# A change to a kernel

A Trainium2 kernel in raw Bass. Each change is traced through the code before it is run; then its result is given, and at the end why.

## The kernel

This version passes the check below. Parts that the changes do not touch are left out, as marked.

~~~python
from contextlib import ExitStack
import numpy as np
import concourse.bass as bass
from concourse import mybir
F32 = mybir.dt.float32
BF16 = mybir.dt.bfloat16
ALU = mybir.AluOpType
ACT = mybir.ActivationFunctionType
AX_X = mybir.AxisListType.X
B, H, W, C = 8, 16, 16, 64
BH, J = 2, 4
HW = H * W
POS = J * HW
NT = 2 * POS
P = 128
E1 = 128
NS = H
TOK = B * W
# ... lines 19 to 21 left out
BANK = 512
GEPS = 1e-5
GC = 0.044715
GS = float(np.sqrt(2.0 / np.pi))
# ... lines 26 to 39 stand in the diff
    return at
NCONST = _const_layout()
# ... lines 42 to 44 left out
    for name, width in (("conv_bias", 2), ("conv_gamma", 2), ("conv_beta", 2), ("conv_alpha", 1), ("wk", P), ("wv", P),
                        ("wq", P), ("gates", 6), ("mats_e", 3 * C), ("w1_0", E1), ("attn_q", P),
                        ("attn_k", P), ("attn_v", P), ("scan_w", 3 * P), ("scan_b", 3), ("out_w", P), ("out_b", 1),
                        ("ln_gamma", 1), ("ln_beta", 1)):
# ... lines 49 to 52 left out
def conv_attn_scan_kernel(nc, xs_d, band_d, const_d, param_d, out_d):
    ctx = ExitStack()
    with ctx:
        def sb(name, shape):
            return ctx.enter_context(nc.sbuf_tensor(name, shape, F32))
        sems = {}
        def sem(name):
            if name not in sems:
                sems[name] = ctx.enter_context(nc.semaphore(name))
            return sems[name]
        ps = ctx.enter_context(nc.psum_tensor("ps", [P, 8, BANK], F32))
# ... lines 64 to 66 left out
        def cst(name, rows=P):
            a, b = CONST_COLS[name]
            return const[0:rows, a:b]
        def par(name):
            a, b = PARAM_COLS[name]
            return param[:, a:b]
        ident = cst("ident")
# ... lines 74 to 87 left out
        conv_cols, mem_cols, att_cols = carve(arena_conv), carve(arena_mem), carve(arena_att)
# ... lines 89 to 92 left out
        inv512 = sb("inv512", [P, P])
        gst = sb("gst", [P, 4, 256])
        xpad = conv_cols(2, B, C + 2)
# ... lines 96 to 106 left out
        nsm = sb("nsm", [P, 8, J])
        kraw = sb("kraw", [P, POS])
# ... lines 109 to 119 stand in the diff
        eta_e = sb("eta_e", [P, NS * 8])
# ... lines 121 to 160 stand in the diff
        w10m = sb("w10m", [P, E1])
        w11m = sb("w11m", [P, E1])
# ... lines 163 to 171 left out
        rs = att_cols(P)
        attx = (qraw, qt)
# ... lines 174 to 179 stand in the diff
        mem_again, att_again, conv_again = carve(arena_mem), carve(arena_att), carve(arena_conv)
        lam = mem_again(B * ROW)
# ... lines 182 to 186 left out
        fb = conv_again(HW * (B + 1))
# ... lines 188 to 194 stand in the diff
        og = uf
# ... lines 196 to 226 left out
        def _(pool):
# ... lines 228 to 277 stand in the diff
            separators(lam, H)
# ... lines 279 to 294 left out
            def both_along_h(n):
                cols = slice(2 * n * ROW, 2 * (n + 1) * ROW)
# ... lines 297 to 310 left out
        def _(act):
# ... lines 312 to 320 left out
            for m in range(2):
                act.activation(relu_p[:, m, :], ps[:, m, :], ACT.Relu, bias=csm[:, 5, m:m + 1],
                               scale=csm[:, 4, m:m + 1]).then_inc(sem("relu"), 1)
                act.activation(relu_n[:, m, :], ps[:, m, :], ACT.Relu, bias=csm[:, 7, m:m + 1],
                               scale=csm[:, 6, m:m + 1]).then_inc(sem("relu"), 1)
            act.wait_ge(sem("x1_tp"), 1)
            for n in (1, 0):
                if n == 0:
                    act.wait_ge(sem("bn_part"), 2)
                act.activation(xc[:, n * BANK:(n + 1) * BANK], ps[:, 2 + n, :], ACT.Copy).then_inc(sem("x1_ready"), 1)
            act.wait_ge(sem("nvar"), 1)
            act.activation(nsm[:, 2, :], nsm[:, 1, :], ACT.Sqrt, bias=cst("eps")).then_inc(sem("nstd"), 1)
            act.preload_act_table_set("gelu_apprx_tanh_and_others")
            act.wait_ge(sem("gate_done"), 1)
            act.activation(gates[:, :], psf[0:6, 0:POS], ACT.Tanh, scale=0.5).then_inc(sem("gate_sig"), 1)
            act.wait_ge(sem("kq_done"), 1)
            act.activation(sq[:, :, :], ps[:, 2:4, :], ACT.Square).then_inc(sem("kq_sq"), 1)
            act.preload_act_table_set("sqrt_and_others")
            act.activation(kraw[:, :], psf[:, 2 * BANK:4 * BANK], ACT.Copy).then_inc(sem("kraw"), 1)
            act.wait_ge(sem("kq_sum"), 1)
# ... lines 341 to 390 stand in the diff
                for n in range(4):
                    act.wait_ge(sem("zf_done"), 4 * i + n + 1)
                    act.activation(uf[:, n * BANK:(n + 1) * BANK], ps[:, UP_BANKS[i][n], :], ACT.Gelu_apprx_tanh).then_inc(sem("uf_ready"), 1)
                if i == 0:
                    act.wait_ge(sem("wm_tp"), 2)
                    act.activation(w11m[:, :], ps[:, 6, 0:E1], ACT.Copy).then_inc(sem("wm_ready"), 1)
            act.wait_ge(sem("nvar"), 2)
            act.activation(nsm[:, 2, :], nsm[:, 1, :], ACT.Sqrt, bias=cst("eps")).then_inc(sem("nstd"), 1)
            act.wait_ge(sem("pool_set"), POOL_SET["kv"])
            act.wait_ge(sem("aqkv_done"), 3)
            act.activation(vpad[:, :, 3:3 + H, 3:3 + W], bhw(psf[:, 4 * BANK:6 * BANK], J), ACT.Copy).then_inc(sem("av_ready"), 1)
            dph_scale = float((C // NHD) ** -0.5)
            for half, (first, end) in enumerate(EXP_PARTS):
                act.wait_ge(sem("sub_ready"), half + 1)
                act.activation(ex[:, first * P:end * P], att[:, first:end, :].rearrange("p k n -> p (k n)"), ACT.Exp,
                               scale=dph_scale).then_inc(sem("exp_done"), 1)
# ... lines 407 to 419 left out
            act.wait_ge(sem("pool_set"), POOL_SET["scan"])
# ... lines 421 to 453 left out
        def _(dve):
            linked = [0]
            def link(ins):
                linked[0] += 1
                ins.then_inc(sem("dve_link"), 1)
                dve.wait_ge(sem("dve_link"), linked[0])
# ... lines 460 to 468 left out
            dve.wait_ge(sem("pool_set"), POOL_SET["xpad"])
# ... lines 470 to 505 left out
            def group_norm(n):
# ... lines 507 to 529 left out
                dve.tensor_tensor(nsm[:, 1, :], nsm[:, 1, :], nsm[:, 3, :], ALU.subtract).then_inc(sem("nvar"), 1)
                dve.wait_ge(sem("nstd"), n + 1)
                link(dve.reciprocal(nsm[:, 5, :], nsm[:, 2, :]))
                for j in range(J):
# ... lines 534 to 544 stand in the diff
               .then_inc(sem("vals"), 1)
            dve.wait_ge(sem("kq_norm"), 1)
            link(dve.tensor_scalar(k_inv[:, :], k_inv[:, :], 1e-12, None, ALU.max))
# ... lines 548 to 554 stand in the diff
                s = slice(64 * b2, 64 * b2 + 64)
                last = dve.tensor_tensor(kbd[:, :].rearrange("p (t j g w) -> p g t j w", t=NS, j=J, g=BH)[s, b2],
                                         kraw[s, :].rearrange("p (j t w) -> p t j w", j=J, t=NS),
                                         psf[s, 2 * BANK:4 * BANK].rearrange("p (j t w) -> p t j w", j=J, t=NS), ALU.mult)
            last.then_inc(sem("kbd_ready"), 1)
            dve.wait_ge(sem("coef_ps"), 1)
            for i, buf in ((0, eta_e), (1, keep_e)):
                dve.tensor_copy(buf[:, :].rearrange("p (t j g) -> p g j t", t=NS, j=J),
                                ps[:, 1, 128 * i:128 * i + 128].rearrange("p (g j t) -> p g j t", g=BH, j=J))
# ... lines 564 to 649 stand in the diff
            dve.wait_ge(sem("w11_new"), NS + 1)
            dve.wait_ge(sem("w20_new"), NS + 1)
# ... lines 652 to 660 stand in the diff
            dve.tensor_tensor(hf[:, :], psf[:, 4 * BANK:6 * BANK], qt[:, :], ALU.add).then_inc(sem("hf_ready"), 1)
            dve.wait_ge(sem("hf_ready"), 1)
            link(dve.tensor_tensor(xh[:, :], xc[:, :], hf[:, :], ALU.add))
# ... lines 664 to 666 left out
            dve.tensor_scalar(wout[0:C, :], par("out_w")[0:C, 0:C], par("ln_gamma")[0:C], None, ALU.mult).then_inc(sem("wout"), 1)
            dve.wait_ge(sem("pool_set"), POOL_SET["kv"] - 1)
            dve.wait_ge(sem("aqkv_done"), 1)
            dve.tensor_copy(kpad[:, :, 3:3 + H, 3:3 + W], bhw(psf[:, 2 * BANK:4 * BANK], J)).then_inc(sem("ak_ready"), 1)
# ... lines 671 to 725 left out
            dve.tensor_copy(cm[:, 0:C], cst("center"))
# ... lines 727 to 774 left out
        def _(pe):
# ... lines 776 to 778 left out
            pe.wait_ge(sem("pool_set"), POOL_SET["zero"])
            keep_warm(0, 7)
            pe.wait_ge(sem("pool_set"), POOL_SET["inv512"])
# ... lines 782 to 838 left out
            def turn_all(at, src):
                for i in range(2 * J):
                    mm = pe.transpose(psf[:, at * BANK + i * P:at * BANK + (i + 1) * P], src[:, i * P:(i + 1) * P], ident)
# ... lines 842 to 844 left out
            project(6, par("wv"), xn).then_inc(sem("v_done"), 1)
# ... lines 846 to 856 left out
            for j in range(J):
                mm = pe.matmul(ps[:, 1, 384:384 + NS], cst("tok_sel", 6)[:, j * P:(j + 1) * P], vals[:, j * NS:(j + 1) * NS],
                               start=(j == 0), stop=(j == J - 1))
            mm.then_inc(sem("coef_ps"), 1)
            pe.wait_ge(sem("kq_sq"), 2)
            pe.wait_ge(sem("kq_norm"), 1)
            square_sums(2 * J * BH).then_inc(sem("kq_sum"), 1)
# ... lines 864 to 965 stand in the diff
            pe.wait_ge(sem("q_spread"), 1)
# ... lines 967 to 969 left out
            def up(w, src, i):
                for n in range(4):
                    bh, half = n // 2, n % 2
# ... lines 973 to 976 left out
            def down(w, bank, i):
                for n in range(4):
                    bh, half = n // 2, n % 2
                    pe.wait_ge(sem("uf_ready"), 4 * i + n + 1)
                    mm = pe.matmul(ps[64 * bh:64 * bh + 64, bank + half, :], w, uf[:, n * BANK:(n + 1) * BANK], start=True, stop=True)
# ... lines 982 to 987 stand in the diff
            down(wme[:, 0, :], 4, 0)
# ... lines 989 to 997 left out
            project(2, par("attn_k"), xn, 1).then_inc(sem("aqkv_done"), 1)
            project(0, par("attn_q"), xn).then_inc(sem("aqkv_done"), 1)
            project(4, par("attn_v"), xn).then_inc(sem("aqkv_done"), 1)
            for n in range(NK):
# ... lines 1002 to 1004 left out
                for half in range(2):
                    for i in range(J):
                        mm = pe.matmul(psf[32 * i:32 * i + 32, 2 * BANK + n * P:2 * BANK + (n + 1) * P],
# ... lines 1008 to 1081 left out
            for q in range(2):
                for b in range(B):
                    i = q * B + b
                    mm = pe.matmul(psf[:, i * P:(i + 1) * P], tot[:, (2 * b + q) * P:(2 * b + q + 1) * P], cm[:, :], start=True, stop=True)
                    if b % 4 == 3:
                        mm.then_inc(sem("out_mm"), 1)
def _constants():
    c = np.zeros((P, NCONST), np.float32)
    def put(name, value):
        a, b = CONST_COLS[name]
        v = np.asarray(value, np.float32).reshape(-1, b - a)
# ... lines 1093 to 1100 stand in the diff
    put("dup64", i[:, None] % 64 == i[None] % 64)
    ch = 2 * (i // 4) + i % 2
# ... lines 1103 to 1109 stand in the diff
        half[3 * b2 + 2, 0, b2] = 1
        half[3 * b2 + 1, 1, b2] = 1
        for j in range(J):
            tok[3 * b2, j, j, b2] = 1
# ... lines 1114 to 1119 left out
    for half in range(2):
# ... lines 1121 to 1141 left out
    def put(name, value):
        a, b = PARAM_COLS[name]
        blk[:, a:b] = np.asarray(value).reshape(P, b - a)
    def rows16(v):
        return np.repeat(np.asarray(v).reshape(2, 8), 16, axis=1).T
# ... lines 1147 to 1178 left out
~~~

## The check

Each version is built for the chip and then run in the instruction-level simulator with its race detector on. The run must end, and the outputs must be finite and agree with the reference within bounds. A version can fail by a data race, a semaphore race, a deadlock, NaN or inf, wrong values, a read of memory that it has not written, or a refusal by the build. The simulator fills memory that was never written with NaN and refuses most reads of bytes that still belong to an earlier tile. The race detector takes semaphore waits and drains, with what follows from them, as order. Queue order serves between TensorE's matmuls and transposes, except in the row-tile case below; on another engine it does not order a compute instruction's write after an earlier compute instruction's read, whatever the distance. It also counts as data races, when nothing orders them, two engines on one PSUM bank and 32-partition quadrant, reads included; two matmuls from different row tiles of one tiling mode into one bank and quadrant; and two Pool instructions in which different Q7 cores both read or both write the same 16 partitions, the cores being counted from each operand's start partition. A wait on an engine's compute instruction covers its earlier compute instructions. Most reads of SBUF or PSUM bytes last written under another tensor's name are refused, padding included.

## Change 1, to the kernel above

~~~diff
--- before.py
+++ after.py
@@ -26,14 +26,15 @@
 EXP_PARTS = ((0, 4), (4, NK))
 NORM_BANK = (7, 7, 5)
 UP_BANKS = ((0, 1, 3, 7), (0, 1, 2, 3))
-POOL_SET = {"zero": 1, "inv512": 2, "xpad": 3, "bd": 10, "kv": 12, "scan": 16}
+POOL_SET = {"zero": 1, "inv512": 2, "xpad": 3, "bd": 5, "kv": 7, "scan": 11}
+MOMENTUM = ((0, BANK // 2), (0, 0), (2, BANK // 2), (2, 0))
 GRAD_SCALE = 2.0 / (W * C)
 MAX_LR = 0.1
 CONST_COLS = {}
 def _const_layout():
     at = 0
-    for name, width in (("ident", P), ("twice", P), ("own_half", P), ("pair_half", P), ("sum16", P), ("ones64", P), ("dup64", P),
-                        ("center", C), ("center_t", P), ("block_j", J), ("half_sel", 2 * P), ("tok_sel", J * P), ("gate_scale", 2),
+    for name, width in (("ident", P), ("pair_half", P), ("sum16", P), ("ones64", P), ("dup64", P),
+                        ("center", C), ("center_t", P), ("half_sel", 2 * P), ("tok_sel", J * P), ("gate_scale", 2),
                         ("eps", 1), ("head_sum", 2 * 32)):
         CONST_COLS[name] = (at, at + width)
         at += width
@@ -109,11 +110,11 @@
         qraw = sb("qraw", [P, POS])
         nrm = sb("nrm", [P, POS])
         qt = sb("qt", [P, POS])
-        kbd = sb("kbd", [P, NS * TOK])
-        vbd = sb("vbd", [P, NS * TOK])
+        k_all = sb("kbd", [P, (NS + 1) * TOK])
+        kbd = k_all[:, 0:NS * TOK]
+        k_now = sb("k_now", [P, P])
+        v_neg = sb("v_neg", [P, NS * TOK])
         silu_ex = sb("silu_ex", [P, NT])
-        k_now = sb("k_now", [P, P])
-        k_tok = sb("k_tok", [P, P])
         gates = sb("gates", [6, POS])
         gsum = sb("gsum", [6, J * NS])
         vals = sb("vals", [6, J * NS])
@@ -121,40 +122,33 @@
         keep_e = sb("keep_e", [P, NS * 8])
         eta_d = sb("eta_d", [P, NS * J])
         keep_d = sb("keep_d", [P, NS * J])
-        keep_now = sb("keep_now", [P, 12])
         lrn = sb("lrn", [P, NS])
-        lrh = sb("lrh", [P, NS])
         we = mem_cols(3, 8 * C)
         w10 = mem_cols(J * E1)
         wd = mem_cols(3, J * E1)
         qe = mem_cols(3, 8 * C)
         q10 = mem_cols(J * E1)
+        tok_lr = mem_cols(4, P)
+        tok_raw = mem_cols(4, P)
+        dz0_tok = mem_cols(P)
+        dh_tok = mem_cols(P)
+        mem_cols(BANK + 2 * P)
         zero = sb("zero", [P, BANK])
         zero_bf = zero[:, 0:BANK // 2].bitcast(BF16)
         act_u = sb("act_u", [P, 2, P])
         z_sq = sb("z_sq", [P, 2, P])
-        z_cp = sb("z_cp", [P, 2, P])
         z_y = sb("z_y", [P, 2, P])
-        z_t = sb("z_t", [P, 2, P])
-        z_t2 = sb("z_t2", [P, 2, P])
-        z_s1 = sb("z_s1", [P, 2, P])
-        z_s2 = sb("z_s2", [P, 2, P])
         z_g = sb("z_g", [P, 2, P])
+        z_e = sb("z_e", [P, 2, P])
+        z_f = sb("z_f", [P, 2, P])
+        z_p = sb("z_p", [P, 2, P])
+        z_t0 = sb("z_t0", [P, 2, P])
         h1bd = sb("h1bd", [P, P])
-        h1mv = sb("h1mv", [P, P])
-        h1_tok = sb("h1_tok", [P, P])
-        spread_now = sb("spread_now", [P, J])
         k_inv = sb("k_inv", [P, 2 * J * BH])
         q_inv = sb("q_inv", [P, 2 * J * BH])
         rbd = sb("rbd", [P, P])
         dhbd = sb("dhbd", [P, P])
         dz1 = sb("dz1", [P, P])
-        u_tok = sb("u_tok", [P, 2, P])
-        dz_tok = sb("dz_tok", [P, 3, P])
-        k_fbd = mem_cols(BANK)
-        h1_fbd = mem_cols(BANK)
-        r_fbd = mem_cols(BANK)
-        dh_fbd = mem_cols(BANK)
         wme = sb("wme", [P, 3, C])
         wms = sb("wms", [P, 3, C])
         w11s = sb("w11s", [P, 2, C])
@@ -174,6 +168,12 @@
         ex = silu_ex[:, 0:NK * P]
         acc = hf
         prod = (prod2[:, 0], prod2[:, 1], uf[:, 0:POS], uf[:, POS:2 * POS])
+        def momentum(m, pairs=slice(0, 2)):
+            bank, col = MOMENTUM[m]
+            return ps[:, bank + pairs.start:bank + pairs.stop, col:col + BANK // 2]
+        def two_banks(buf):
+            return buf.rearrange("p (b n) -> p b n", b=2)
+        th1 = ps[:, 4, P:2 * P]
         def acc_half(i):
             return slice(i * POS // 2, (i + 1) * POS // 2)
         ROW = W * (H + 1)
@@ -188,7 +188,7 @@
         rb = sb("rb", [P, HW * (B + 1)])
         tot = conv_again(NT)
         xrow = mem_again(2, J, P)
-        sig_i = vbd
+        sig_i = v_neg
         silu = silu_ex
         rest = kbd
         forget_neg = sb("forget_neg", [P, 1])
@@ -228,50 +228,47 @@
             pool.memset(zero[:, :], 0.0).then_inc(sem("pool_set"), 1)
             pool.memset(inv512[:, :], 1.0 / 512.0).then_inc(sem("pool_set"), 1)
             pool.memset(xpad[:, :, :, :], 0.0).then_inc(sem("pool_set"), 1)
-            pool.memset(kbd[:, :], 0.0).then_inc(sem("pool_set"), 1)
-            pool.memset(vbd[:, :], 0.0).then_inc(sem("pool_set"), 1)
-            pool.memset(h1bd[:, :], 0.0).then_inc(sem("pool_set"), 1)
-            pool.memset(rbd[:, :], 0.0).then_inc(sem("pool_set"), 1)
-            pool.memset(dhbd[:, :], 0.0).then_inc(sem("pool_set"), 1)
-            pool.memset(r_fbd[:, :], 0.0).then_inc(sem("pool_set"), 1)
-            pool.memset(u_tok[:, 1, :], 0.0).then_inc(sem("pool_set"), 1)
+            pool.memset(k_all[:, :], 0.0).then_inc(sem("pool_set"), 1)
+            pool.memset(v_neg[:, :], 0.0).then_inc(sem("pool_set"), 1)
             pool.memset(kpad[:, :, :, :], 0.0).then_inc(sem("pool_set"), 1)
             pool.memset(vpad[:, :, :, :], 0.0).then_inc(sem("pool_set"), 1)
             pool.wait_ge(sem("const_in"), 16)
-            pool.wait_ge(sem("coef_ready"), 1)
+            pool.sem_inc(sem("pool_past"), 1)
             with pool.Fori(0, NS) as t:
-                pool.wait_ge(sem("g10"), t + 1)
-                pool.wait_ge(sem("coef_ready"), 1)
-                pool.tensor_copy(k_now[:, :], kbd[:, bass.ts(t, P)]).then_inc(sem("k_now"), 1)
-                pool.tensor_copy(keep_now[:, 0:8], keep_e[:, bass.ts(t, 8)]).then_inc(sem("keep_now"), 1)
-                pool.tensor_copy(keep_now[:, 8:12], keep_d[:, bass.ts(t, J)]).then_inc(sem("keep_now"), 1)
-                pool.tensor_tensor(spread_now[:, :], cst("block_j"), lrh[:, bass.ds(t, 1)].broadcast_to([P, J]),
-                                   ALU.mult).then_inc(sem("keep_now"), 1)
-                pool.wait_ge(sem("keep_now"), 3 * t + 3)
-                def kept_part(m, new, done):
+                def kept_part(m, new):
                     pool.wait_ge(sem(new), t + 1)
+                    pool.sem_inc(sem("pool_past"), 1)
                     pool.tensor_tensor(qe[:, m, :].rearrange("p (b d) -> p b d", b=8),
                                        we[:, m, :].rearrange("p (b d) -> p b d", b=8),
-                                       keep_now[:, 0:8].unsqueeze(2).broadcast_to([P, 8, C]),
-                                       ALU.mult).then_inc(sem(done), 1)
-                kept_part(1, "w11_new", "q_11")
-                kept_part(0, "w20_new", "q_20")
-                pool.wait_ge(sem("h1_ready"), t + 1)
-                pool.wait_ge(sem("v_ready"), 2)
-                pool.tensor_tensor(h1mv[:, :], h1bd[:, :], vbd[:, bass.ts(t, P)], ALU.subtract).then_inc(sem("h1mv"), 1)
-                pool.wait_ge(sem("k_tok"), t + 1)
-                pool.tensor_tensor(k_fbd[:, :].rearrange("p (j n) -> p j n", j=J),
-                                   k_tok[:, :].unsqueeze(1).broadcast_to([P, J, P]),
-                                   spread_now[:, :].unsqueeze(2).broadcast_to([P, J, P]), ALU.mult).then_inc(sem("k_fbd"), 1)
-                kept_part(2, "w21_new", "q_21")
-                pool.wait_ge(sem("w10_new"), t + 1)
+                                       keep_e[:, bass.ts(t, 8)].unsqueeze(2).broadcast_to([P, 8, C]),
+                                       ALU.mult).then_inc(sem("kept_" + new), 1)
+                def slope_factor(i, squared, ready, done):
+                    pool.wait_ge(sem(squared), t + 1)
+                    pool.sem_inc(sem("pool_past"), 1)
+                    pool.tensor_scalar(z_e[:, i, :], z_sq[:, i, :], 6.0 * GC * GS, 2.0 * GS, ALU.mult, ALU.add).then_inc(sem("pool_link"), 1)
+                    pool.wait_ge(sem(ready), t + 1)
+                    pool.wait_ge(sem("pool_link"), 5 * t + 3 * i + 1)
+                    pool.tensor_tensor(z_f[:, i, :], z_e[:, i, :], act_u[:, i, :], ALU.mult).then_inc(sem("pool_link"), 1)
+                    pool.wait_ge(sem("pool_link"), 5 * t + 3 * i + 2)
+                    pool.sem_inc(sem("pool_past"), 1)
+                    pool.tensor_scalar(z_g[:, i, :], z_f[:, i, :], -1.0, None, ALU.add).then_inc(sem(done), 1)
+                kept_part(1, "w11_new")
+                pool.wait_ge(sem("w10_new"), 2 * t + 2)
+                pool.sem_inc(sem("pool_past"), 1)
                 pool.tensor_tensor(q10[:, :].rearrange("p (j e) -> p j e", j=J), w10[:, :].rearrange("p (j e) -> p j e", j=J),
-                                   keep_now[:, 8:12].unsqueeze(2).broadcast_to([P, J, E1]),
-                                   ALU.mult).then_inc(sem("q_10"), 1)
-                pool.wait_ge(sem("h1_tok"), t + 1)
-                pool.tensor_tensor(h1_fbd[:, :].rearrange("p (j n) -> p j n", j=J),
-                                   h1_tok[:, :].unsqueeze(1).broadcast_to([P, J, P]),
-                                   spread_now[:, :].unsqueeze(2).broadcast_to([P, J, P]), ALU.mult).then_inc(sem("h1_fbd"), 1)
+                                   keep_d[:, bass.ts(t, J)].unsqueeze(2).broadcast_to([P, J, E1]),
+                                   ALU.mult).then_inc(sem("kept_w10_new"), 1)
+                slope_factor(0, "z0_sq", "u0_ready", "factor0")
+                pool.wait_ge(sem("tanh0"), t + 1)
+                pool.sem_inc(sem("pool_past"), 1)
+                pool.tensor_scalar(z_t0[:, 1, :], z_t0[:, 0, :], -1.0, None, ALU.add).then_inc(sem("pool_link"), 1)
+                pool.wait_ge(sem("factor0"), t + 1)
+                pool.wait_ge(sem("pool_link"), 5 * t + 3)
+                pool.tensor_tensor(z_p[:, 0, :], z_t0[:, 1, :], z_g[:, 0, :], ALU.mult).then_inc(sem("slope0"), 1)
+                pool.wait_ge(sem("slope0"), t + 1)
+                slope_factor(1, "z1_sq", "u1_ready", "factor1")
+                kept_part(0, "w20_new")
+                kept_part(2, "w21_new")
             def separators(buf, length):
                 pool.memset(buf[:, :].rearrange("p (n s) -> p n s", s=length + 1)[:, :, 0], 0.0).then_inc(sem("pool_set"), 1)
             pool.wait_ge(sem("hf_done"), 2)
@@ -341,50 +338,50 @@
             act.activation(k_inv[:, :], ps[:, 0, 0:2 * J * BH], ACT.Sqrt).then_inc(sem("kq_norm"), 1)
             act.wait_ge(sem("kq_done"), 2)
             act.activation(sq[:, :, :], ps[:, 4:6, :], ACT.Square).then_inc(sem("kq_sq"), 1)
-            act.wait_ge(sem("pool_set"), POOL_SET["bd"] - 2)
+            act.wait_ge(sem("pool_set"), POOL_SET["bd"])
             act.wait_ge(sem("v_done"), 1)
             for b2 in range(BH):
-                act.activation(vbd[:, :].rearrange("p (t j g w) -> p g t j w", t=NS, j=J, g=BH)[64 * b2:64 * b2 + 64, b2],
+                act.activation(v_neg[:, :].rearrange("p (t j g w) -> p g t j w", t=NS, j=J, g=BH)[64 * b2:64 * b2 + 64, b2],
                                psf[64 * b2:64 * b2 + 64, 6 * BANK:8 * BANK].rearrange("p (j t w) -> p t j w", j=J, t=NS),
-                               ACT.Copy).then_inc(sem("v_ready"), 1)
+                               ACT.Copy, scale=-1.0).then_inc(sem("v_ready"), 1)
             act.activation(qraw[:, :], psf[:, 4 * BANK:6 * BANK], ACT.Copy).then_inc(sem("qraw"), 1)
             act.wait_ge(sem("kq_sum"), 2)
             act.activation(q_inv[:, :], ps[:, 0, 2 * J * BH:4 * J * BH], ACT.Sqrt).then_inc(sem("kq_norm"), 1)
             act.preload_act_table_set("gelu_apprx_tanh_and_others")
+            act.wait_ge(sem("kbd_ready"), 1)
+            act.activation(k_now[:, :], k_all[:, 0:P], ACT.Copy).then_inc(sem("k_now"), 1)
             with act.Fori(0, NS) as t:
-                def hidden(i, done, ready, kept):
+                def hidden(i, done, ready, squared):
                     act.wait_ge(sem(done), t + 1)
                     act.activation(act_u[:, i, :], ps[:, 4, P * i:P * i + P], ACT.Gelu_apprx_tanh).then_inc(sem(ready), 1)
-                    act.activation(z_sq[:, i, :], ps[:, 4, P * i:P * i + P], ACT.Square)
-                    act.activation(z_cp[:, i, :], ps[:, 4, P * i:P * i + P], ACT.Copy).then_inc(sem(kept), 1)
-                def tanh(i, y, th):
+                    act.activation(z_sq[:, i, :], ps[:, 4, P * i:P * i + P], ACT.Square).then_inc(sem(squared), 1)
+                def tanh(i, out, y, th):
                     act.wait_ge(sem(y), t + 1)
-                    act.activation(z_t[:, i, :], z_y[:, i, :], ACT.Tanh, scale=GS * GC).then_inc(sem(th), 1)
-                def tanh_sq(i, th, t2):
-                    act.wait_ge(sem(th), t + 1)
-                    act.activation(z_t2[:, i, :], z_t[:, i, :], ACT.Square).then_inc(sem(t2), 1)
-                def turned(m, bank, tp, cp):
+                    act.activation(out, z_y[:, i, :], ACT.Tanh, scale=GS * GC).then_inc(sem(th), 1)
+                def turned(m, tp, cp, scale=1.0):
                     act.wait_ge(sem(tp), t + 1)
-                    act.activation(wd[:, m, :], ps[:, bank, :], ACT.Copy).then_inc(sem(cp), 1)
-                def token_rows(out, bank, col, tp, done):
-                    act.wait_ge(sem(tp), t + 1)
-                    act.activation(out, ps[:, bank, col:col + P], ACT.Copy).then_inc(sem(done), 1)
-                hidden(0, "z0_done", "u0_ready", "z0_kept")
-                turned(1, 7, "w11_tp", "w11_d")
-                token_rows(k_tok[:, :], 6, 0, "k_tp", "k_tok")
-                token_rows(u_tok[:, 0, :], 7, P, "u0_tp", "u0_tok")
-                tanh(0, "y0", "tanh0")
-                tanh_sq(0, "tanh0", "t2_0")
-                hidden(1, "z1_done", "u1_ready", "z1_kept")
-                turned(2, 6, "w21_tp", "w21_d")
-                token_rows(h1_tok[:, :], 7, 0, "h1_tp", "h1_tok")
-                tanh(1, "y1", "tanh1")
-                tanh_sq(1, "tanh1", "t2_1")
-                token_rows(u_tok[:, 1, :], 7, P, "u1_tp", "u1_tok")
-                turned(0, 6, "w20_tp", "w20_d")
-                act.wait_ge(sem("dz1_tp"), t + 1)
-                act.activation(dz_tok[:, 1:3, :], ps[:, 6, 2 * P:4 * P].rearrange("p (s n) -> p s n", s=2), ACT.Copy)\
-                   .then_inc(sem("dz1_tok"), 1)
+                    act.activation(wd[:, m, :], ps[:, 6, :], ACT.Copy, scale=scale).then_inc(sem(cp), 1)
+                def evicted(out, bank, col, done, ready):
+                    act.wait_ge(sem(done), t + 1)
+                    act.activation(out, ps[:, bank, col:col + P], ACT.Copy).then_inc(sem(ready), 1)
+                hidden(0, "z0_done", "u0_ready", "z0_sq")
+                turned(1, "w11_tp", "w11_d")
+                tanh(0, z_t0[:, 0, :], "y0", "tanh0")
+                evicted(h1bd[:, :], 5, 0, "h1_ps", "h1_ready")
+                turned(2, "w21_tp", "w21_d", -0.5)
+                hidden(1, "z1_done", "u1_ready", "z1_sq")
+                evicted(rbd[:, :], 5, P, "h2_ps", "r_ready")
+                tanh(1, th1, "y1", "tanh1")
+                act.wait_ge(sem("lr_tp"), t + 1)
+                act.activation(tok_lr[:, :, :], ps[:, 7, :].rearrange("p (s n) -> p s n", s=4), ACT.Copy,
+                               scale=lrn[:, bass.ds(t, 1)]).then_inc(sem("tok_lr"), 1)
+                turned(0, "w20_tp", "w20_d", -0.5)
+                evicted(dhbd[:, :], 4, 3 * P, "dh1_ps", "dh1_ready")
+                act.wait_ge(sem("raw_tp"), t + 1)
+                act.activation(tok_raw[:, 0:3, :], ps[:, 7, 0:3 * P].rearrange("p (s n) -> p s n", s=3), ACT.Copy)\
+                   .then_inc(sem("tok_raw"), 1)
+                evicted(dh_tok[:, :], 6, 0, "dh1_tp", "dh_tok")
+                act.activation(k_now[:, :], k_all[:, bass.ds(t * P + P, P)], ACT.Copy).then_inc(sem("k_now"), 1)
             act.wait_ge(sem("wm_tp"), 1)
             act.activation(w10m[:, :], ps[:, 6, 0:E1], ACT.Copy, scale=1.0 / B).then_inc(sem("wm_ready"), 1)
             for i in range(2):
@@ -534,11 +531,11 @@
                     dve.tensor_scalar(xn[:, j * HW:(j + 1) * HW], xc[:, j * HW:(j + 1) * HW], nsm[:, 0, j:j + 1],
                                       nsm[:, 5, j:j + 1], ALU.subtract, ALU.mult).then_inc(sem("xn_ready"), 1)
             group_norm(0)
-            for m, new, buf in ((0, "w20_new", we), (1, "w11_new", we), (2, "q_21", qe)):
-                dve.tensor_copy(buf[:, m, :].rearrange("p (b d) -> p b d", b=8),
-                                par("mats_e")[:, m * C:(m + 1) * C].unsqueeze(1).broadcast_to([P, 8, C])).then_inc(sem(new), 1)
-            dve.tensor_copy(w10[:, :].rearrange("p (j e) -> p j e", j=J), par("w1_0").unsqueeze(1).broadcast_to([P, J, E1]))\
-               .then_inc(sem("w10_new"), 1)
+            for m, new in ((1, "w11_new"), (0, "w20_new"), (2, "w21_new")):
+                dve.tensor_copy(qe[:, m, :].rearrange("p (b d) -> p b d", b=8),
+                                par("mats_e")[:, m * C:(m + 1) * C].unsqueeze(1).broadcast_to([P, 8, C])).then_inc(sem("kept_" + new), 1)
+            dve.tensor_copy(q10[:, :].rearrange("p (j e) -> p j e", j=J), par("w1_0").unsqueeze(1).broadcast_to([P, J, E1]))\
+               .then_inc(sem("kept_w10_new"), 1)
             dve.wait_ge(sem("gate_sig"), 1)
             link(dve.tensor_reduce(gsum[:, :], gates[:, :].rearrange("p (n w) -> p n w", w=W), AX_X, ALU.add))
             dve.tensor_scalar(vals[:, :], gsum[:, :], cst("gate_scale", 6)[:, 0:1], cst("gate_scale", 6)[:, 1:2], ALU.mult, ALU.add)\
@@ -548,7 +545,7 @@
             link(dve.reciprocal(k_inv[:, :], k_inv[:, :]))
             dve.tensor_copy(nrm[:, :].rearrange("p (n c) -> p n c", c=C),
                             k_inv[:, :].unsqueeze(2).broadcast_to([P, 2 * J * BH, C])).then_inc(sem("k_spread"), 1)
-            dve.wait_ge(sem("pool_set"), POOL_SET["bd"] - 2)
+            dve.wait_ge(sem("pool_set"), POOL_SET["bd"])
             dve.wait_ge(sem("kraw"), 1)
             dve.wait_ge(sem("inv_tp"), 1)
             for b2 in range(BH):
@@ -564,86 +561,64 @@
             for i, buf in ((0, eta_d), (1, keep_d)):
                 dve.tensor_copy(buf[:, :].rearrange("p (t j) -> p j t", t=NS),
                                 ps[:, 1, 256 + 64 * i:320 + 64 * i].rearrange("p (j t) -> p j t", j=J))
-            dve.tensor_copy(lrn[:, :], ps[:, 1, 384:384 + NS])
-            dve.tensor_scalar(lrh[:, :], ps[:, 1, 384:384 + NS], 0.5, None, ALU.mult).then_inc(sem("coef_ready"), 1)
+            dve.tensor_copy(lrn[:, :], ps[:, 1, 384:384 + NS]).then_inc(sem("coef_ready"), 1)
             dve.wait_ge(sem("kq_norm"), 2)
             link(dve.tensor_scalar(q_inv[:, :], q_inv[:, :], 1e-12, None, ALU.max))
             link(dve.reciprocal(q_inv[:, :], q_inv[:, :]))
             dve.tensor_copy(hf[:, :].rearrange("p (n c) -> p n c", c=C),
                             q_inv[:, :].unsqueeze(2).broadcast_to([P, 2 * J * BH, C])).then_inc(sem("q_spread"), 1)
-            dve.wait_ge(sem("m_zero"), 3)
-            dve.wait_ge(sem("g10"), 1)
             dve.wait_ge(sem("coef_ready"), 1)
+            for grad in ("g10", "g21", "g11", "g20"):
+                dve.wait_ge(sem(grad), 1)
+            def updated(m, new, grad, count):
+                dve.wait_ge(sem(grad), count)
+                dve.wait_ge(sem("kept_" + new), count)
+                dve.tensor_tensor(two_banks(we[:, m, :]), momentum(m), two_banks(qe[:, m, :]), ALU.add).then_inc(sem(new), 1)
+            def updated_w10(half, count):
+                dve.wait_ge(sem("g10"), count)
+                dve.wait_ge(sem("kept_w10_new"), count)
+                cols = slice(half * BANK // 2, (half + 1) * BANK // 2)
+                dve.tensor_tensor(w10[:, cols], momentum(3, slice(half, half + 1)), q10[:, cols], ALU.add).then_inc(sem("w10_new"), 1)
             with dve.Fori(0, NS) as t:
                 def mom_scale(m):
+                    v = momentum(m)
                     if m < 3:
-                        v = ps[:, m, :].rearrange("p (b d) -> p b d", b=8)
-                        dve.tensor_tensor(v, v, eta_e[:, bass.ts(t, 8)].unsqueeze(2).broadcast_to([P, 8, C]), ALU.mult)\
-                           .then_inc(sem("scaled"), 1)
+                        v = v.rearrange("p b (i d) -> p b i d", d=C)
+                        eta = eta_e[:, bass.ts(t, 8)].rearrange("p (b i) -> p b i", b=2).unsqueeze(3).broadcast_to([P, 2, 4, C])
                     else:
-                        v = ps[:, 3, :].rearrange("p (j e) -> p j e", j=J)
-                        dve.tensor_tensor(v, v, eta_d[:, bass.ts(t, J)].unsqueeze(2).broadcast_to([P, J, E1]), ALU.mult)\
-                           .then_inc(sem("scaled"), 1)
-                def arg(i, kept, y):
-                    dve.wait_ge(sem(kept), t + 1)
-                    dve.scalar_tensor_tensor(z_y[:, i, :], z_sq[:, i, :], 1.0 / GC, z_cp[:, i, :], ALU.add, ALU.mult)\
+                        v = v.rearrange("p b (i e) -> p b i e", e=E1)
+                        eta = eta_d[:, bass.ts(t, J)].rearrange("p (b i) -> p b i", b=2).unsqueeze(3).broadcast_to([P, 2, 2, E1])
+                    dve.tensor_tensor(v, v, eta, ALU.mult).then_inc(sem("scaled"), 1)
+                def arg(i, squared, y):
+                    dve.wait_ge(sem(squared), t + 1)
+                    dve.scalar_tensor_tensor(z_y[:, i, :], z_sq[:, i, :], 1.0 / GC, ps[:, 4, P * i:P * i + P], ALU.add, ALU.mult)\
                        .then_inc(sem(y), 1)
-                def slope_1(i, t2):
-                    dve.wait_ge(sem(t2), t + 1)
-                    dve.scalar_tensor_tensor(z_s1[:, i, :], z_t2[:, i, :], -1.0, z_cp[:, i, :], ALU.add, ALU.mult).then_inc(sem("slope"), 1)
-                def slope_2(i):
-                    dve.wait_ge(sem("slope"), 6 * t + 3 * i + 1)
-                    dve.scalar_tensor_tensor(z_s2[:, i, :], z_sq[:, i, :], 1.0 / (3.0 * GC), z_s1[:, i, :], ALU.add, ALU.mult)\
-                       .then_inc(sem("slope"), 1)
-                def slope_3(i):
-                    dve.wait_ge(sem("slope"), 6 * t + 3 * i + 2)
-                    dve.scalar_tensor_tensor(z_g[:, i, :], z_s2[:, i, :], -3.0 * GC * GS, z_t[:, i, :], ALU.mult, ALU.add)\
-                       .then_inc(sem("slope"), 1)
-                def by_pair(out, col, tp, done, scale):
-                    dve.wait_ge(sem(tp), t + 1)
-                    dve.scalar_tensor_tensor(out[:, :].rearrange("p (j n) -> p j n", j=J),
-                                             ps[:, 7, col:col + P].unsqueeze(1).broadcast_to([P, J, P]), scale,
-                                             cst("block_j").unsqueeze(2).broadcast_to([P, J, P]), ALU.mult, ALU.mult)\
-                       .then_inc(sem(done), 1)
-                def updated(m, grad, q, done):
-                    dve.wait_ge(sem(grad), t + (1 if m < 3 else 2))
-                    dve.wait_ge(sem(q), t + 1)
-                    if m < 3:
-                        dve.tensor_tensor(we[:, m, :], ps[:, m, :], qe[:, m, :], ALU.add).then_inc(sem(done), 1)
-                    else:
-                        dve.tensor_tensor(w10[:, :], ps[:, 3, :], q10[:, :], ALU.add).then_inc(sem(done), 1)
+                updated_w10(0, t + 1)
+                updated_w10(1, t + 1)
+                updated(1, "w11_new", "g20", t + 1)
+                updated(0, "w20_new", "g20", t + 1)
+                arg(0, "z0_sq", "y0")
+                updated(2, "w21_new", "g21", t + 1)
                 mom_scale(1)
-                dve.wait_ge(sem("h1_ps"), t + 1)
-                dve.tensor_tensor(h1bd[:, :], ps[:, 5, 0:P], cst("own_half"), ALU.mult).then_inc(sem("h1_ready"), 1)
-                arg(0, "z0_kept", "y0")
-                updated(2, "g21", "q_21", "w21_new")
                 mom_scale(2)
-                slope_1(0, "t2_0")
-                arg(1, "z1_kept", "y1")
-                slope_2(0)
-                slope_3(0)
-                dve.wait_ge(sem("h2_ps"), t + 1)
-                dve.tensor_tensor(rbd[:, :], ps[:, 5, P:2 * P], cst("own_half"), ALU.mult).then_inc(sem("r_ready"), 1)
-                slope_1(1, "t2_1")
-                slope_2(1)
-                slope_3(1)
-                dve.wait_ge(sem("slope"), 6 * t + 6)
+                arg(1, "z1_sq", "y1")
+                mom_scale(3)
+                dve.wait_ge(sem("factor1"), t + 1)
+                dve.wait_ge(sem("tanh1"), t + 1)
+                dve.scalar_tensor_tensor(z_p[:, 1, :], th1, -1.0, z_g[:, 1, :], ALU.add, ALU.mult).then_inc(sem("slope1"), 1)
+                dve.wait_ge(sem("slope1"), t + 1)
                 dve.wait_ge(sem("du1_done"), t + 1)
-                dve.scalar_tensor_tensor(dz1[:, :], z_g[:, 1, :], 1.0, ps[:, 4, 2 * P:3 * P], ALU.add, ALU.mult).then_inc(sem("dz1_ready"), 1)
-                by_pair(r_fbd, 2 * P, "r_tp", "r_fbd", lrn[:, bass.ds(t, 1)])
-                dve.wait_ge(sem("dh1_ps"), t + 1)
-                dve.scalar_tensor_tensor(dhbd[:, :], ps[:, 5, 2 * P:3 * P], 0.5, cst("own_half"), ALU.mult, ALU.mult)\
-                   .then_inc(sem("dh1_ready"), 1)
-                mom_scale(3)
-                dve.wait_ge(sem("dz1_tok"), t + 1)
+                dve.scalar_tensor_tensor(dz1[:, :], z_p[:, 1, :], -2.0, ps[:, 5, 2 * P:3 * P], ALU.add, ALU.mult).then_inc(sem("dz1_ready"), 1)
+                mom_scale(0)
+                dve.wait_ge(sem("tok_raw"), t + 1)
                 dve.wait_ge(sem("du0_done"), t + 1)
-                dve.scalar_tensor_tensor(dz_tok[:, 0, :], dz_tok[:, 2, :], 1.0, ps[:, 4, 3 * P:4 * P], ALU.add, ALU.mult)\
+                dve.scalar_tensor_tensor(dz0_tok[:, :], tok_raw[:, 2, :], -2.0, ps[:, 5, 3 * P:4 * P], ALU.add, ALU.mult)\
                    .then_inc(sem("dz0_ready"), 1)
-                by_pair(dh_fbd, 3 * P, "dh1_tp", "dh_fbd", lrn[:, bass.ds(t, 1)])
-                mom_scale(0)
-                updated(3, "g10", "q_10", "w10_new")
-                updated(1, "g11", "q_11", "w11_new")
-                updated(0, "g20", "q_20", "w20_new")
+            updated_w10(0, NS + 1)
+            updated_w10(1, NS + 1)
+            updated(1, "w11_new", "g20", NS + 1)
+            updated(0, "w20_new", "g20", NS + 1)
+            updated(2, "w21_new", "g21", NS + 1)
             dve.wait_ge(sem("qraw"), 1)
             dve.wait_ge(sem("inv_tp"), 2)
             dve.tensor_tensor(qt[:, :], qraw[:, :], psf[:, 4 * BANK:6 * BANK], ALU.mult).then_inc(sem("qt_ready"), 1)
@@ -652,9 +627,7 @@
             link(dve.tensor_reduce(wms[:, 0:2, :], we[:, 0:2, :].rearrange("p m (b d) -> p m d b", b=8), AX_X, ALU.add))
             dve.tensor_scalar(w11s[:, :, :], wms[:, 1, :].unsqueeze(1).broadcast_to([P, 2, C]), 1.0 / B, None, ALU.mult)
             dve.tensor_scalar(wme[:, 0, :], wms[:, 0, :], 1.0 / B, None, ALU.mult).then_inc(sem("wm_sum"), 1)
-            dve.wait_ge(sem("g21"), NS + 1)
-            dve.wait_ge(sem("q_21"), NS + 1)
-            link(dve.tensor_tensor(we[:, 2, :], ps[:, 2, :], qe[:, 2, :], ALU.add))
+            dve.wait_ge(sem("w21_new"), NS + 1)
             link(dve.tensor_reduce(wms[:, 2, :], we[:, 2, :].rearrange("p (b d) -> p d b", b=8), AX_X, ALU.add))
             dve.tensor_scalar(wme[:, 2, :], wms[:, 2, :], 1.0 / B, None, ALU.mult).then_inc(sem("wm_sum"), 1)
             dve.wait_ge(sem("hf_done"), 1)
@@ -864,102 +837,111 @@
             pe.wait_ge(sem("v_ready"), 2)
             keep_warm(6, 2)
             pe.wait_ge(sem("kbd_ready"), 1)
-            for m in (2, 3, 0, 1):
-                if m == 0:
+            for bank, grad in ((2, "g10"), (3, "g21"), (0, "g11"), (1, "g20")):
+                if bank == 0:
                     pe.wait_ge(sem("kq_norm"), 2)
                     pe.wait_ge(sem("coef_ready"), 1)
-                pe.matmul(ps[:, m, :], zero_bf[:, 0:P], zero_bf[:, :], start=True, stop=True)\
-                  .then_inc(sem("m_zero" if m < 3 else "g10"), 1)
+                pe.matmul(ps[:, bank, :], zero_bf[:, 0:P], zero_bf[:, :], start=True, stop=True).then_inc(sem(grad), 1)
             pe.wait_ge(sem("v_ready"), 2)
             pe.wait_ge(sem("qraw"), 1)
             pe.wait_ge(sem("pool_set"), POOL_SET["bd"])
             with pe.Fori(0, NS) as t:
-                def per_pair(bank, col, w, x, start=True):
+                def by_halves(bank, col, w, x, pairs=range(J)):
+                    for j in pairs:
+                        for h in range(2):
+                            mm = pe.matmul(ps[64 * h:64 * h + 64, bank, col + 32 * j:col + 32 * j + 32],
+                                           w[:, P * j + 64 * h:P * j + 64 * h + 64], x[:, 32 * j:32 * j + 32], start=True, stop=True)
+                    return mm
+                def by_image(bank, col, w, x):
                     for j in range(J):
-                        mm = pe.matmul(ps[:, bank, col + 32 * j:col + 32 * j + 32], w[:, P * j:P * j + P],
-                                       x[:, 32 * j:32 * j + 32], start=start, stop=True, skip_group_check=not start)
+                        for g in range(BH):
+                            n = 32 * j + W * g
+                            mm = pe.matmul(ps[64 * g:64 * g + 64, bank, col + n:col + n + W], w[:, P * j + 64 * g:P * j + 64 * g + 64],
+                                           x[:, n:n + W], start=False, stop=True, skip_group_check=True)
                     return mm
-                def begin(col, scale, x):
-                    pe.matmul(ps[:, 5, col:col + P], cst(scale), x, start=True, stop=False, skip_group_check=True)
+                def begin(bank, col, x):
+                    pe.matmul(ps[:, bank, col:col + P], ident, x, start=True, stop=False, skip_group_check=True)
                 def turn(bank, col, x):
                     return pe.transpose(ps[:, bank, col:col + P], x, ident)
-                def turn_weights(bank, m):
+                def turn_weights(m):
                     for j in range(J):
-                        mm = turn(bank, P * j, we[:, m, P * j:P * j + P])
+                        mm = turn(6, P * j, we[:, m, P * j:P * j + P])
                     return mm
-                def gradient(m, left, right, half):
-                    cols = slice(half * BANK // 2, (half + 1) * BANK // 2)
-                    return pe.matmul(ps[:, m, cols], left, right[:, cols], start=False, stop=False, skip_group_check=True)
-                pe.wait_ge(sem("w10_new"), t + 1)
-                for j in range(J):
-                    mm = pe.matmul(ps[:, 4, 32 * j:32 * j + 32], w10[:, P * j:P * j + P], kbd[:, bass.ds(t * P + 32 * j, 32)],
-                                   start=True, stop=True)
-                mm.then_inc(sem("z0_done"), 1)
+                def gradient(m, j, left, right):
+                    bank, col = MOMENTUM[m]
+                    col += P * (j % 2)
+                    return pe.matmul(ps[:, bank + j // 2, col:col + P], left[32 * j:32 * j + 32, :], right[32 * j:32 * j + 32, :],
+                                     start=False, stop=False, skip_group_check=True)
+                pe.wait_ge(sem("k_now"), t + 1)
+                pe.wait_ge(sem("w10_new"), 2 * t + 1)
+                by_halves(4, 0, w10, k_now, (0, 1))
+                pe.wait_ge(sem("w10_new"), 2 * t + 2)
+                by_halves(4, 0, w10, k_now, (2, 3)).then_inc(sem("z0_done"), 1)
                 pe.wait_ge(sem("w11_new"), t + 1)
-                turn_weights(7, 1).then_inc(sem("w11_tp"), 1)
-                begin(0, "ident", kbd[:, bass.ts(t, P)])
+                turn_weights(1).then_inc(sem("w11_tp"), 1)
+                begin(5, 0, k_now[:, :])
+                turn(7, 3 * P, k_now[:, :])
                 pe.wait_ge(sem("w20_new"), t + 1)
                 pe.wait_ge(sem("u0_ready"), t + 1)
-                per_pair(5, 0, we[:, 0, :], act_u[:, 0, :], start=False).then_inc(sem("h1_ps"), 1)
-                pe.wait_ge(sem("k_now"), t + 1)
-                turn(6, 0, k_now[:, :]).then_inc(sem("k_tp"), 1)
-                gradient(2, u_tok[:, 1, :], r_fbd, 1).then_inc(sem("g21"), 1)
+                by_image(5, 0, we[:, 0, :], act_u[:, 0, :]).then_inc(sem("h1_ps"), 1)
+                turn(7, 0, act_u[:, 0, :])
                 pe.wait_ge(sem("w11_d"), t + 1)
-                turn(7, P, act_u[:, 0, :]).then_inc(sem("u0_tp"), 1)
-                pe.wait_ge(sem("z0_kept"), t + 1)
+                pe.wait_ge(sem("w21_new"), t + 1)
+                turn_weights(2).then_inc(sem("w21_tp"), 1)
+                pe.wait_ge(sem("y0"), t + 1)
                 pe.wait_ge(sem("h1_ready"), t + 1)
-                per_pair(4, P, wd[:, 1, :], h1bd).then_inc(sem("z1_done"), 1)
-                pe.wait_ge(sem("u0_tok"), t + 1)
-                turn(7, 0, h1bd[:, :]).then_inc(sem("h1_tp"), 1)
-                pe.wait_ge(sem("k_tok"), t + 1)
-                pe.wait_ge(sem("w21_new"), t + 1)
-                turn_weights(6, 2).then_inc(sem("w21_tp"), 1)
-                pe.wait_ge(sem("h1mv"), t + 1)
-                begin(P, "ident", h1mv[:, :])
+                by_halves(4, P, wd[:, 1, :], h1bd).then_inc(sem("z1_done"), 1)
+                turn(7, P, h1bd[:, :])
+                begin(5, P, v_neg[:, bass.ts(t, P)])
+                pe.matmul(ps[:, 5, P:2 * P], ident, h1bd[:, :], start=False, stop=False, skip_group_check=True)
                 pe.wait_ge(sem("u1_ready"), t + 1)
-                per_pair(5, P, we[:, 2, :], act_u[:, 1, :], start=False).then_inc(sem("h2_ps"), 1)
-                pe.wait_ge(sem("h1_tok"), t + 1)
-                turn(7, P, act_u[:, 1, :]).then_inc(sem("u1_tp"), 1)
+                by_image(5, P, we[:, 2, :], act_u[:, 1, :]).then_inc(sem("h2_ps"), 1)
                 pe.wait_ge(sem("w21_d"), t + 1)
-                turn_weights(6, 0).then_inc(sem("w20_tp"), 1)
-                pe.wait_ge(sem("z1_kept"), t + 1)
+                turn_weights(0).then_inc(sem("w20_tp"), 1)
                 pe.wait_ge(sem("r_ready"), t + 1)
-                per_pair(4, 2 * P, wd[:, 2, :], rbd).then_inc(sem("du1_done"), 1)
-                pe.wait_ge(sem("u1_tok"), t + 1)
-                turn(7, 2 * P, rbd[:, :]).then_inc(sem("r_tp"), 1)
-                begin(2 * P, "twice", rbd[:, :])
+                by_halves(5, 2 * P, wd[:, 2, :], rbd).then_inc(sem("du1_done"), 1)
+                turn(7, 2 * P, rbd[:, :]).then_inc(sem("lr_tp"), 1)
+                pe.wait_ge(sem("slope1"), t + 1)
+                begin(4, 3 * P, rbd[:, :])
                 pe.wait_ge(sem("dz1_ready"), t + 1)
-                per_pair(5, 2 * P, we[:, 1, :], dz1, start=False).then_inc(sem("dh1_ps"), 1)
+                by_image(4, 3 * P, we[:, 1, :], dz1).then_inc(sem("dh1_ps"), 1)
+                pe.wait_ge(sem("tok_lr"), t + 1)
+                turn(7, 0, act_u[:, 1, :])
+                turn(7, P, dz1[:, :])
+                pe.wait_ge(sem("slope0"), t + 1)
+                turn(7, 2 * P, z_p[:, 0, :]).then_inc(sem("raw_tp"), 1)
                 pe.wait_ge(sem("w20_d"), t + 1)
-                turn(6, 2 * P, dz1[:, :])
-                turn(6, 3 * P, z_g[:, 0, :]).then_inc(sem("dz1_tp"), 1)
-                pe.wait_ge(sem("scaled"), 4 * t + 2)
-                pe.wait_ge(sem("r_fbd"), t + 1)
-                gradient(2, u_tok[:, 1, :], r_fbd, 0)
                 pe.wait_ge(sem("dh1_ready"), t + 1)
                 for j in range(J):
-                    mm = pe.matmul(ps[32 * j:32 * j + 32, 4, 3 * P:4 * P], dhbd[:, 32 * j:32 * j + 32], wd[:, 0, P * j:P * j + P],
+                    mm = pe.matmul(ps[32 * j:32 * j + 32, 5, 3 * P:4 * P], dhbd[:, 32 * j:32 * j + 32], wd[:, 0, P * j:P * j + P],
                                    start=True, stop=True)
                 mm.then_inc(sem("du0_done"), 1)
-                turn(7, 3 * P, dhbd[:, :]).then_inc(sem("dh1_tp"), 1)
-                pe.wait_ge(sem("dz1_tok"), t + 1)
-                pe.wait_ge(sem("h1_fbd"), t + 1)
-                gradient(1, dz_tok[:, 1, :], h1_fbd, 0)
-                pe.wait_ge(sem("scaled"), 4 * t + 3)
-                pe.wait_ge(sem("k_fbd"), t + 1)
+                turn(6, 0, dhbd[:, :]).then_inc(sem("dh1_tp"), 1)
+                u0_lr, h1_lr, r_lr, k_lr = (tok_lr[:, i, :] for i in range(4))
+                u1_raw, dz1_raw = tok_raw[:, 0, :], tok_raw[:, 1, :]
+                pe.wait_ge(sem("tok_raw"), t + 1)
+                pe.wait_ge(sem("scaled"), 4 * t + 4)
+                gradient(1, 0, dz1_raw, h1_lr)
+                gradient(1, 2, dz1_raw, h1_lr)
+                gradient(2, 1, u1_raw, r_lr)
+                gradient(2, 3, u1_raw, r_lr).then_inc(sem("pe_round"), 1)
+                pe.wait_ge(sem("pe_round"), 2 * t + 1)
+                gradient(1, 1, dz1_raw, h1_lr)
+                gradient(1, 3, dz1_raw, h1_lr).then_inc(sem("g11"), 1)
+                gradient(2, 0, u1_raw, r_lr)
+                gradient(2, 2, u1_raw, r_lr).then_inc(sem("g21"), 1)
                 pe.wait_ge(sem("dz0_ready"), t + 1)
-                for j in range(J):
-                    mm = pe.matmul(ps[:, 3, P * j:P * j + P], k_fbd[:, P * j:P * j + P], dz_tok[:, 0, :], start=False, stop=False,
-                                   skip_group_check=True)
-                mm.then_inc(sem("g10"), 1)
-                gradient(1, dz_tok[:, 1, :], h1_fbd, 1).then_inc(sem("g11"), 1)
-                pe.wait_ge(sem("scaled"), 4 * t + 4)
-                pe.wait_ge(sem("dh_fbd"), t + 1)
-                gradient(0, u_tok[:, 0, :], dh_fbd, 0)
-                gradient(0, u_tok[:, 0, :], dh_fbd, 1).then_inc(sem("g20"), 1)
-            pe.matmul(ps[:, 2, BANK // 2:], u_tok[:, 1, :], r_fbd[:, BANK // 2:], start=False, stop=False,
-                      skip_group_check=True).then_inc(sem("g21"), 1)
-            pe.wait_ge(sem("w10_new"), NS + 1)
+                pe.wait_ge(sem("dh_tok"), t + 1)
+                gradient(3, 0, k_lr, dz0_tok)
+                gradient(3, 2, k_lr, dz0_tok)
+                gradient(0, 1, u0_lr, dh_tok)
+                gradient(0, 3, u0_lr, dh_tok).then_inc(sem("pe_round"), 1)
+                pe.wait_ge(sem("pe_round"), 2 * t + 2)
+                gradient(3, 1, k_lr, dz0_tok)
+                gradient(3, 3, k_lr, dz0_tok).then_inc(sem("g10"), 1)
+                gradient(0, 0, u0_lr, dh_tok)
+                gradient(0, 2, u0_lr, dh_tok).then_inc(sem("g20"), 1)
+            pe.wait_ge(sem("w10_new"), 2 * NS + 2)
             for j in range(J):
                 mm = pe.matmul(ps[:, 6, 0:E1], cst("dup64"), w10[:, j * E1:(j + 1) * E1], start=(j == 0), stop=(j == J - 1))
             mm.then_inc(sem("wm_tp"), 1)
@@ -982,6 +964,7 @@
                 mm.then_inc(sem("hf_done"), 1)
             pe.wait_ge(sem("w11_new"), NS + 1)
             pe.wait_ge(sem("w20_new"), NS + 1)
+            pe.wait_ge(sem("w21_new"), NS + 1)
             up(w10m, qt, 0)
             pe.wait_ge(sem("wm_sum"), 1)
             pe.transpose(ps[:, 6, 0:E1], w11s[:, :, :].rearrange("p g d -> p (g d)"), ident).then_inc(sem("wm_tp"), 1)
@@ -1093,8 +1076,6 @@
         c[:v.shape[0], a:b] = v
     i = np.arange(P)
     put("ident", np.eye(P))
-    put("twice", 2 * np.eye(P))
-    put("own_half", i[:, None] // 64 == i[None] // W % BH)
     put("pair_half", 0.5 * (i[:, None] // 2 == i[None] // 2))
     put("sum16", (i[:, None] // 16 == i[None] // 16) / 16.0)
     put("ones64", i[:, None] // 64 == i[None] // 64)
@@ -1103,7 +1084,6 @@
     center = (ch[:, None] == np.arange(C)[None]) - 1.0 / C
     put("center", center)
     put("center_t", center.T)
-    put("block_j", i[:, None] // 32 == np.arange(J)[None])
     half = np.zeros((6, 2, BH, 64), np.float32)
     tok = np.zeros((6, J, J, BH, W), np.float32)
     for b2 in range(BH):
~~~

### Trace

1. Hunks in order.
- Constants: `POOL_SET` recounted; `MOMENTUM` packs four momenta into banks 0-3 by halves; three constants dropped.
- Buffers: `k_all` (17 blocks, `kbd` a view), `v_neg`, `tok_lr`, `tok_raw`, `dz0_tok`, `dh_tok`, `z_e/f/p/t0`; `th1 = ps[:, 4, P:2P]`.
- Pool: five memsets fewer; new loop with `slope_factor`, `pool_link`, `pool_past`, `kept_*`.
- ScalarE: negated v, `k_now` copies, evictions, tanh into PSUM.
- VectorE: seeds go to `qe`/`q10`; updates move to the loop top plus a tail.
- TensorE: zeroing posts `g*`; column-tiled forwards; row-tiled gradients with `pe_round`.

2. Counts. Memsets: zero 1, inv512 2, xpad 3, k_all 4, v_neg 5, kpad 6, vpad 7; "scan" keeps its offset of 4. `arena_mem` columns before: common part + 4·512 = 2048; after: 512+512+128+128+768 = 2048, so later carving is unchanged. `pool_link` gains 5 a trip: t=0 waits 1, 2, 3, 4, 5; t=15 waits 76..80; each increment is waited before the next is issued. `w10_new` gains 2 a trip: PE waits 1, 2 at t=0, 31, 32 at t=15, 34 after the tail. `g*` and `kept_*` start at 1 (zeroing, seed) and reach 17 = NS+1. `k_now`: 1 before the loop, PE waits t+1; the last copy reads block 16 of `k_all`, which the memset wrote.

3. Deadlock? Trip 0: VectorE updates need `g*`=1 and the seeds, both present. PE gets `k_now`, `w10_new`, posts `z0_done`. Pool: `w11_new`, `w10_new`, `z0_sq`, `u0_ready`, `tanh0` (needs `y0` from `arg(0)`, after `z0_sq`). ScalarE `turned(2)` needs `w21_tp`, needing `w21_new`, issued after `arg(0)`; PE posts it before waiting on `h1_ready`. `slope1` needs `factor1`, `tanh1`; PE posts `du1_done`, `lr_tp` before waiting `slope1`. ScalarE `w20_tp` precedes `dh1_ps`. `scaled` 4t+4 comes before `dz0_ready`. `kept_part(0/2)` wait only on updates already done. No cycle.

4. Does Pool read `keep_e` unordered now that `coef_ready` is gone? VectorE waits `coef_ready` before its loop, and Pool's first read follows `w11_new`. Covered; `lrn` for ScalarE is covered through `lr_tp` and PE's own `coef_ready` wait.

5. Pool overwrites `qe`/`q10` after the update reads them: waits on `w11_new` t+1, `w10_new` 2t+2, `w20_new`, `w21_new`. The next update overwrites `we` after Pool's read via `kept_*`; after PE's reads via `g*`. `z_e`: written for i=0 after the earlier trip's `pool_link` waits. `z_f`, read by the `z_g` op: next write follows `z0_sq` of t+1, downstream of `slope1`, which waited `factor1`. All Pool operands start at partition 0, 128 partitions, SBUF.

6. Bank 4. ScalarE gelu and square, then VectorE `arg(0)` after `z0_sq`; PE writes z1 after `y0` and `h1_ready`. `hidden(1)`, then `arg(1)` after `z1_sq`; ScalarE writes `th1` after `y1`; VectorE reads `th1` after `tanh1`; PE `begin(4, 3P)` after `slope1`; eviction after `dh1_ps`; the next z0 follows `dh1_ready`. One engine at a time throughout.

7. Bank 5. Does `begin(5, P, v_neg)` meet the h1 eviction? It stands after the `h1_ready` wait. `du1` is written after `r_ready`; VectorE reads it, posts `dz1_ready`, which PE waits before the `du0` write. VectorE's `du0` read posts `dz0_ready`, waited before the next `begin(5, 0)`. Each `begin` clears the bank's bits, sets its own columns, and no other start=True write hits that bank before `by_image` adds: between `begin(5,0)` and its group only bank 7 is written.

8. Bank 6. `turn_weights(2)` after `w11_d`, `turn_weights(0)` after `w21_d`, `turn(6,0,dhbd)` after `w20_d`, next `turn_weights(1)` after `dh_tok`. Bank 7: four turns fill all 512 columns before `lr_tp`; second turns wait `tok_lr`; the next trip follows `tok_raw`. `tok_lr`, `tok_raw`, `dh_tok` rewrites follow PE instructions later than the gradients. ScalarE's `k_now` rewrite follows `dh1_tp`, after all PE reads of it.

9. Momentum banks, VectorE against PE. `updated_w10(0)` reads bank 2 after `g10`. Is a later gradient still writing bank 2? After `g10` come `gradient(0,0)` (bank 0) and `gradient(0,2)` (bank 1) only. `updated_w10(1)` reads bank 3. `updated(1)` and `updated(0)` on banks 0-1 wait `g20`, the last. Gradients of trip t wait `scaled` 4t+4. Scale after read on VectorE: `mom_scale(1)`, `(3)`, `(0)` write what `updated` read; `arg(0)` waited `z0_sq`, downstream of `w10_new` 2t+2, covering m=3. For m=1: `z0_sq` follows `z0_done`, which precedes PE's `w11_new` wait, so that chain does not cover it. Other path: `updated(2)` waits `kept_w21_new` t+1 and `g21`, both earlier than this trip's `w11_new`.

10. Following that suspicion with the lines. `updated(1, "w11_new", "g20", t + 1)` reads `momentum(1)` = `ps[:, 0:2, 0:256]`. `mom_scale(1)` writes the same bytes in place: `dve.tensor_tensor(v, v, eta, ALU.mult)`. VectorE's waits between: `g20`, `kept_w20_new` t+1, `z0_sq` t+1, `g21`, `kept_w21_new` t+1. At t=0 the kept counts are the seeds, issued before. `z0_sq`=1: ScalarE waited `kbd_ready` and `z0_done`=1; PE before `z0_done` waited `k_now` 1, `w10_new` 1 and 2, instructions earlier than `updated(1)`. Nothing includes `w11_new`=1. For t≥1 the kept counts come from Pool's trip t-1, which knew `w11_new`=t only. Likewise `mom_scale(2)` writes `ps[:, 2:4, 256:512]`, read by `updated(2)` two instructions earlier with no wait at all between. The check states that queue order does not order a write after an earlier read on this engine, whatever the distance.

11. Does the passing code have the same gap? It has `updated(2, "g21", "q_21", "w21_new")` directly followed by `mom_scale(2)`, both on `ps[:, 2, :]`, with no wait between, and it passes. So the detector accepts this exact pair: VectorE read of a PSUM momentum, then in-place scaling. This contradicts a plain reading of step 10. The Trainium skill does not say how a detector treats it; its "VectorE: DVE Perf Modes" page warns only of read-after-write. The new pairs have the same instruction forms, engine and memory, so the passing run is direct evidence for them; the suspicion is weakened, not closed by a line.

12. Row tiles. Round 1: row tile 0→bank 0, 2→1, 1→2, 3→3; after `pe_round`: 1→0, 3→1, 0→2, 2→3. Round 3 after `dz0_ready`: 0→2, 2→3, 1→0, 3→1, the same tile per bank as round 2. After `pe_round` 2t+2: 1→2, 3→3, 0→0, 2→1. The next trip starts with 0→0, 2→1, 1→2, 3→3, again matching. The Trainium skill page "PSUM — Partial Sum Buffer" forbids differing row tiles in one bank; none meet unguarded.

13. Values. With u = z(1+T)/2, (T-1)(z_e·u-1)-2 = -(1+T) - z(1-T²)GS(1+3GC z²) = -2·gelu′. `wd[2]` scale -0.5 gives dz1 = gelu′·W r; dh = r + W11 dz1, half the old 2r form, which the old 0.5 also removed. `wd[0]` likewise. Old spread used `lrh` against (1+g)=2gelu′ with unhalved du; new uses `lrn` with gelu′: equal. `by_image` leaves off-half entries at the zero of `begin`. Trip 0: zero momentum plus seeds gives the initial weights. In VectorE's loop, operands are fp32, one PSUM input each.

14. Weighing. No fault is certain. The riskiest accesses are `mom_scale(1/2)` after `updated`, mirrored by passing code, and the row-tiled gradients, closed by `pe.wait_ge(sem("pe_round"), ...)`. A builder refusal of `pool.sem_inc` or the partition-96 operands remains possible. Forecast: a pass, with a data race second.

Verdict before the run: it passes the check (chance of passing: 66 in 100).

### Result

The version passed the check. It also gave the right result on a Trainium2 chip.

## Why change 1 passed

A near version failed with a data race:

~~~text
PsumBankConflict: PSUM bank conflict (core 0): PE WRITE(ps) and the earlier DVE WRITE(ps) both use PSUM bank 0, partitions 0-31, and nothing orders them: the earlier instruction is DVE instruction #81 and engine PE is only synchronized with DVE instructions through #80.
Prior Instruction I-558 : DVE TensorTensor out=[dt.float32@ps_set+256:[[4096, 128], [512, 2], [1, 256]]] in=[dt.float32@ps_set+256:[[4096, 128], [512, 2], [1, 256]], dt.float32@eta_e_set:R[DVE_tmp_540][[128, 128], [1, 8], [0, 64]]] op=AluOpType.mult  update:S[scaled]++1
[cut]
~~~

From that version to this one (the hunks that bear on the fault; 7 others are left out):

~~~diff
--- before.py
+++ after.py
@@ -918,29 +921,25 @@
                 u1_raw, dz1_raw = tok_raw[:, 0, :], tok_raw[:, 1, :]
                 pe.wait_ge(sem("tok_raw"), t + 1)
-                pe.wait_ge(sem("scaled"), 4 * t + 2)
+                pe.wait_ge(sem("scaled"), 4 * t + 4)
                 gradient(1, 0, dz1_raw, h1_lr)
                 gradient(1, 2, dz1_raw, h1_lr)
                 gradient(2, 1, u1_raw, r_lr)
-                gradient(2, 3, u1_raw, r_lr)
-                whole_array(0)
+                gradient(2, 3, u1_raw, r_lr).then_inc(sem("pe_round"), 1)
+                pe.wait_ge(sem("pe_round"), 2 * t + 1)
                 gradient(1, 1, dz1_raw, h1_lr)
                 gradient(1, 3, dz1_raw, h1_lr).then_inc(sem("g11"), 1)
                 gradient(2, 0, u1_raw, r_lr)
                 gradient(2, 2, u1_raw, r_lr).then_inc(sem("g21"), 1)
-                pe.wait_ge(sem("scaled"), 4 * t + 3)
                 pe.wait_ge(sem("dz0_ready"), t + 1)
+                pe.wait_ge(sem("dh_tok"), t + 1)
                 gradient(3, 0, k_lr, dz0_tok)
                 gradient(3, 2, k_lr, dz0_tok)
-                whole_array(2)
+                gradient(0, 1, u0_lr, dh_tok)
+                gradient(0, 3, u0_lr, dh_tok).then_inc(sem("pe_round"), 1)
+                pe.wait_ge(sem("pe_round"), 2 * t + 2)
                 gradient(3, 1, k_lr, dz0_tok)
                 gradient(3, 3, k_lr, dz0_tok).then_inc(sem("g10"), 1)
-                pe.wait_ge(sem("scaled"), 4 * t + 4)
-                pe.wait_ge(sem("dh_tok"), t + 1)
-                pe.wait_ge(sem("w11_new"), t + 2)
                 gradient(0, 0, u0_lr, dh_tok)
-                gradient(0, 2, u0_lr, dh_tok)
-                whole_array(0)
-                gradient(0, 1, u0_lr, dh_tok)
-                gradient(0, 3, u0_lr, dh_tok).then_inc(sem("g20"), 1)
+                gradient(0, 2, u0_lr, dh_tok).then_inc(sem("g20"), 1)
             pe.wait_ge(sem("w10_new"), 2 * NS + 2)
             for j in range(J):
~~~

The riskiest place is the packing of two momenta into each bank pair. `MOMENTUM` puts m=1 at `ps[:, 0:2, 0:256]` and m=0 at `ps[:, 0:2, 256:512]`. The deciding rule is in the check and in the Trainium skill page "PSUM — Partial Sum Buffer": two engines may not use one bank and quadrant at once, even on disjoint columns. The message agrees.

VectorE scales in the order 1, 2, 3, 0, so `scaled` reaches 4t+4 only with `mom_scale(0)`. The message's I-558 (offset 256, two banks, 256 columns, `eta_e`) is that instruction. The near version began its gradients after `scaled` 4t+2. The latest VectorE instruction that PE had waited for was then likely the one that posts `dz1_ready`, which in the printed code stands just before `mom_scale(0)`; that fits "through #80" against #81. The PE write is cut from the message; it is likely `gradient(1, 0, dz1_raw, h1_lr)`, bank 0, columns 0 to 127.

This version has `pe.wait_ge(sem("scaled"), 4 * t + 4)` before the first gradient, so all four scalings have finished. The original kernel also waited for `4 * t + 2`, but there each momentum owned a bank, `ps[:, m, :]`, and that wait covered `mom_scale(1)` and `mom_scale(2)`, so it guarded banks 1 and 2. Banks 3 and 0 were then released by `4 * t + 3` and `4 * t + 4`. The near version on a chip is not run; the page measures collisions for such overlaps.

The trace in hindsight. Step 9 holds the deciding fact, "Gradients of trip t wait `scaled` 4t+4", but never tested it against m=0 and m=1 sharing banks 0-1, and step 14 ranked other accesses as riskier. Steps 10 and 11 raised `mom_scale(1)` and `mom_scale(2)` writing what `updated` had read, and leaned on the original kernel's `updated(2, ...)`, `mom_scale(2)` pair. The pass shows the detector accepts these pairs, although the check's wording on write after read suggests otherwise; no printed line explains it. The pass also settles the doubts on `pool.sem_inc` and partition-96 operands. Step 2's unchanged carving and step 5's start partitions rested on the left-out `carve`.

To carry over. When a change packs several PSUM accumulators into shared banks, recount every wait by bank and quadrant: a matmul into one accumulator must wait for the last VectorE access to any accumulator in that bank and quadrant, not only its own columns.
